# A change to a kernel

A Trainium2 kernel in raw Bass. Each change is traced through the code before it is run; then its result is given, and at the end why.

## The inputs

From the reference program:

~~~python
kernel_name = 'mk_conv_preact_d1_conv_nchw128_4cbdc0'
_drawn_inputs = setup_inputs
def setup_inputs(seed: int = 0):
    np.random.seed(seed)
    _w = jnp.asarray
    def _rec_inputs():
        import jax
        import jax.numpy as jnp
        _gk = jax.random.key(seed)
        x = -9.26e-05 + 0.9999 * jax.random.normal(jax.random.fold_in(_gk, 1), (32, 128, 96, 96), jnp.float32)
        return x
    x = _rec_inputs()
    def _L0_conv_setup():
        import jax, jax.numpy as jnp
        import numpy as np
        from jax import lax
        K = 3
        PAD = (K - 1) // 2
        def _conv1x1(x, w, b):
            return jnp.einsum('nchw,oc->nohw', x, w) + b[None, :, None, None]
        key = jax.random.key(seed)
        ks = jax.random.split(key, 8)
        N, C, H, W = (32, 128, 96, 96)
        m = 4
        Cm = C // m
        planes = 128
        x = jax.random.normal(ks[0], (N, C, H, W), jnp.float32)
        w1 = jax.random.normal(ks[1], (Cm, C), jnp.float32) * 0.05
        b1 = jax.random.normal(ks[2], (Cm,), jnp.float32) * 0.05
        wk = jax.random.normal(ks[3], (Cm,), jnp.float32) * 0.05
        bk = jax.random.normal(ks[4], (Cm,), jnp.float32) * 0.05
        b_adap = jax.random.normal(ks[5], (Cm,), jnp.float32) * 0.05
        w_fuse = jax.random.normal(ks[6], (planes, Cm), jnp.float32) * 0.05
        b_fuse = jax.random.normal(ks[7], (planes,), jnp.float32) * 0.05
        return {'x': x, 'w1': w1, 'b1': b1, 'wk': wk, 'bk': bk, 'b_adap': b_adap, 'w_fuse': w_fuse, 'b_fuse': b_fuse}
    _L0_conv_all = _L0_conv_setup()
    _L0_conv_in = {k: v for k, v in _L0_conv_all.items() if k in ('w1', 'b1', 'wk', 'bk', 'b_adap', 'w_fuse', 'b_fuse', )}
    del _L0_conv_all
    return {
        "x": x,
        "L0_conv_w1": _L0_conv_in["w1"],
        "L0_conv_b1": _L0_conv_in["b1"],
        "L0_conv_wk": _L0_conv_in["wk"],
        "L0_conv_bk": _L0_conv_in["bk"],
        "L0_conv_b_adap": _L0_conv_in["b_adap"],
        "L0_conv_w_fuse": _L0_conv_in["w_fuse"],
        "L0_conv_b_fuse": _L0_conv_in["b_fuse"],
    }
def setup_inputs(seed=0):
    import zlib
    import numpy as np
    out = dict(_drawn_inputs(seed))
    spreads = {}
    factors = {'L0_conv_b_adap': 3.937}
    for name, (base, spread) in spreads.items():
        noise = np.random.default_rng([zlib.crc32(name.encode()), seed]).standard_normal(out[name].shape)
        drawn = base * np.exp(spread * noise) if base else spread * noise
        out[name] = jnp.asarray(drawn.astype(out[name].dtype))
    for name, factor in factors.items():
        out[name] = (out[name] * factor).astype(out[name].dtype)
    return out
~~~

## The kernel

This version passes the check below.

~~~python
import numpy as np
import concourse.bass as bass
from concourse import mybir
from contextlib import ExitStack
N, C, HGT, WID = 32, 128, 96, 96
PIX = HGT * WID
CM = 32
P = 128
GROUP = C // 32
EPS = 1e-5
TAPS = 9
CHUNKS = P // CM
CROWS = HGT // CHUNKS
CPIX = CROWS * WID
FROWS, FW = CROWS + 2, WID + 2
THIRDS = 3
TPIX = PIX // THIRDS
BLK = HGT // 3
AUNITS = [(0, 5), (5, 4), (9, 4), (13, 4), (17, 4), (21, 5)]
NA = len(AUNITS)
BROWS = 4
NB = CROWS // BROWS
BPIX = BROWS * WID
BANK = 512
CU = 2 * BANK
NC = PIX // CU
NX = 4
SETS = P // 32
HEAD, REST = 0, 1
SLOTS = 4
LAST, TSLOT = 2, 3
POOL_ADDS = (4, 7)
def dve_adds(u):
    return u - sum(v < u for v in POOL_ADDS)
def conv_kernel(nc, x_d, w1_d, vec_d, wf_d, const_d, out_d):
    f32, f32r, bf16 = mybir.dt.float32, mybir.dt.float32r, mybir.dt.bfloat16
    ALU, ACT, AX = mybir.AluOpType, mybir.ActivationFunctionType, mybir.AxisListType
    ctx = ExitStack()
    with ctx:
        def sb(name, shape, dt=f32):
            return ctx.enter_context(nc.sbuf_tensor(name, shape, dt))
        def sem(name):
            return ctx.enter_context(nc.semaphore(name))
        x_sb = sb("x_sb", [P, NX, PIX])
        f_sb = sb("f_sb", [P, FROWS, FW])
        fields = [sb(f"fields{i}", [P, CPIX], f32r) for i in range(2)]
        heads = [sb(f"heads{i}", [P, BPIX], f32r) for i in range(2)]
        z_sb = sb("z_sb", [P, 2, BANK])
        squares = sb("squares", [P, TPIX // 2], bf16)
        pairs = sb("pairs", [P, TPIX // 2])
        tapw = [[sb(f"tapw{i}{h}", [P, CHUNKS * P], f32r) for h in range(2)] for i in range(2)]
        w1_sb = sb("w1_sb", [P, P])
        w1_fold = sb("w1_fold", [P, 2, P])
        wf_sb = sb("wf_sb", [P, CHUNKS, P])
        tapsel = sb("tapsel", [P, P])
        const_sb = sb("const_sb", [P, 2 * P + 6])
        group_avg = const_sb[:, 0:P]
        slotmask = const_sb[:, P:2 * P]
        restmask = const_sb[:, 2 * P:2 * P + 1]
        minus_half = const_sb[:, 2 * P + 1:2 * P + 2]
        badap_mask = const_sb[:, 2 * P + 2:2 * P + 3]
        one_half_more = const_sb[:, 2 * P + 3:2 * P + 4]
        per_pixel = const_sb[:, 2 * P + 4:2 * P + 5]
        vec_sb = sb("vec_sb", [P, 5])
        b1, wk, bk, badap, bfuse = (vec_sb[:, i:i + 1] for i in range(5))
        tapcols = sb("tapcols", [P, 3, 32])
        zbias = sb("zbias", [P, 1])
        badap0 = sb("badap0", [P, 1])
        stats = sb("stats", [P, 2, THIRDS, 3])
        pooled = sb("pooled", [P, 2, TAPS + 1])
        fbias = sb("fbias", [P, 2])
        gates = sb("gates", [P, 2, TAPS])
        warm = sb("warm", [P, 1])
        sm = sb("sm", [P, 24])
        var_eps = sb("var_eps", [P, 1])
        ab_ps = [ctx.enter_context(nc.psum_tensor(f"ab_ps{i}", [P, BANK], f32)) for i in range(3)]
        c_ps = [ctx.enter_context(nc.psum_tensor(f"c_ps{i}", [P, 2, BANK], f32)) for i in range(2)]
        small_ps = ctx.enter_context(nc.psum_tensor("small_ps", [P, BANK], f32))
        mean_ps, var_ps = small_ps[:, 0:1], small_ps[:, 1:2]
        gate_ps = small_ps[:, 2:2 + TAPS + 1]
        zb_ps = small_ps[:, 16:17]
        w_loaded = sem("w_loaded")
        warm_zeroed = sem("warm_zeroed")
        wf_zeroed = sem("wf_zeroed")
        wf_loaded = sem("wf_loaded")
        tapcols_zeroed = sem("tapcols_zeroed")
        ready_dve = sem("ready_dve")
        ready_pool = sem("ready_pool")
        zb_summed = sem("zb_summed")
        x_loaded = [[sem(f"x_loaded{b}{t}") for t in range(THIRDS)] for b in range(NX)]
        x_stored = [[sem(f"x_stored{b}{t}") for t in range(THIRDS)] for b in range(NX)]
        pairs_ready = sem("pairs_ready")
        squared = sem("squared")
        summed = sem("summed")
        maxed = sem("maxed")
        pool_step = sem("pool_step")
        mean_own = sem("mean_own")
        mean_summed = sem("mean_summed")
        mean_ready = sem("mean_ready")
        spread_own = sem("spread_own")
        var_summed = sem("var_summed")
        var_ready = sem("var_ready")
        fold_ready = sem("fold_ready")
        gates_summed = sem("gates_summed")
        fbias_ready = sem("fbias_ready")
        gates_ready = sem("gates_ready")
        tapsel_ready = sem("tapsel_ready")
        tapw_summed = sem("tapw_summed")
        tapw_head = sem("tapw_head")
        tapw_rest = sem("tapw_rest")
        ab_summed = sem("ab_summed")
        f_ready = sem("f_ready")
        edges_zeroed = sem("edges_zeroed")
        head_ready = sem("head_ready")
        fields_ready = sem("fields_ready")
        c_summed = sem("c_summed")
        c_added = sem("c_added")
        c_copied = sem("c_copied")
        c_pool_added = sem("c_pool_added")
        class Img:
            def __init__(self, it, k):
                self.it, self.k = it, k
                self.buf, self.par = k % NX, k % 2
            def __add__(self, d):
                return Img(self.it, self.k + d)
            def n(self, per, more):
                if isinstance(self.it, int):
                    return (NX * self.it + self.k) * per + more
                assert self.k * per + more > 0
                return self.it * (NX * per) + (self.k * per + more)
            def use(self, more):
                if isinstance(self.it, int):
                    return 16 * (self.it + self.k // NX + more)
                assert self.k // NX + more > 0
                return self.it * 16 + 16 * (self.k // NX + more)
            def dram(self, ap, t):
                if isinstance(self.it, int):
                    return ap[NX * self.it + self.k, :, t * TPIX:(t + 1) * TPIX]
                return ap[bass.ds(self.it * NX + self.k, 1), :, t * TPIX:(t + 1) * TPIX].rearrange(
                    "o c w -> (o c) w")
        def wait(eng, s, value):
            if not isinstance(value, int) or value > 0:
                eng.wait_ge(s, value)
        def xt(img, t):
            return x_sb[:, img.buf, t * TPIX:(t + 1) * TPIX]
        def run_slots(eng, slot, first=2):
            trips = (N - 4) // NX
            for s in range(-2, first):
                slot(Img(0, s), s)
            with eng.Fori(0, trips) as it:
                for j in range(first, first + NX):
                    slot(Img(it, j), None)
            for s in range(first + trips * NX, N + 1):
                slot(Img(0, s), s)
        def fold_at(s):
            return (3, 4, 5) if s == 0 else (2, 4, 5) if s == 1 else (0, 2, 3)
        def has(s, d):
            return s is None or 0 <= s + d < N
        block = ctx.enter_context(nc.Block())
        @block.sync
        def _(sp):
            def load(img, t):
                wait(sp, x_stored[img.buf][t], img.use(0))
                sp.dma_start(xt(img, t), img.dram(x_d, t)).then_inc(x_loaded[img.buf][t], 16)
            for n in range(2):
                for t in range(THIRDS):
                    load(Img(0, n), t)
                if n == 0:
                    sp.dma_start(const_sb[:], const_d).then_inc(w_loaded, 16)
                    sp.dma_start(vec_sb[:], vec_d).then_inc(w_loaded, 16)
                    sp.dma_start(w1_sb[:], w1_d).then_inc(w_loaded, 16)
                    sp.wait_ge(wf_zeroed, 1)
                    for q in range(CHUNKS):
                        sp.dma_start(wf_sb[q * CM:(q + 1) * CM, q, :], wf_d).then_inc(wf_loaded, 16)
            def slot(img, s):
                if has(s, 3) and (s is None or s > -2):
                    for t in range(THIRDS):
                        load(img + 3, t)
            run_slots(sp, slot, first=1)
            for img in range(N - NX, N):
                for t in range(THIRDS):
                    sp.wait_ge(x_stored[img % NX][t], 16 * (img // NX + 1))
        @block.gpsimd
        def _(pool):
            nc.gpsimd.memset(f_sb[:], 0.0).then_inc(ready_pool, 1)
            def pair(img, t):
                third = xt(img, t)
                wait(pool, x_loaded[img.buf][t], img.use(1))
                wait(pool, summed, img.n(THIRDS, t))
                nc.gpsimd.tensor_tensor(pairs[:], third[:, 0:TPIX // 2], third[:, TPIX // 2:TPIX],
                                        ALU.add).then_inc(pairs_ready, 1)
            STEPS = 15
            def then(ins, img, k):
                ins.then_inc(pool_step, 1)
                pool.wait_ge(pool_step, img.n(STEPS, k))
            def fold_means(img):
                st = stats[:, img.par]
                wait(pool, squared, img.n(6, 6))
                wait(pool, summed, img.n(THIRDS, THIRDS))
                then(nc.gpsimd.tensor_tensor(sm[:, 0:3], st[:, 0, :], st[:, 1, :], ALU.add), img, 1)
                then(nc.gpsimd.tensor_tensor(sm[:, 20:23], sm[:, 0:3], st[:, 2, :], ALU.add), img, 2)
                nc.gpsimd.tensor_tensor(sm[:, 4:5], sm[:, 20:21], per_pixel, ALU.mult).then_inc(mean_own, 1)
                then(nc.gpsimd.tensor_tensor(sm[:, 3:4], sm[:, 21:22], sm[:, 22:23], ALU.add), img, 3)
                pool.wait_ge(mean_own, img.n(1, 1))
                then(nc.gpsimd.tensor_tensor(sm[:, 5:6], sm[:, 3:4], per_pixel, ALU.mult), img, 4)
                then(nc.gpsimd.tensor_tensor(sm[:, 6:7], sm[:, 4:5], x_sb[:, img.buf, 0:1], ALU.subtract),
                     img, 5)
                then(nc.gpsimd.tensor_tensor(sm[:, 7:8], sm[:, 6:7], sm[:, 6:7], ALU.mult), img, 6)
                then(nc.gpsimd.tensor_tensor(sm[:, 8:9], sm[:, 5:6], sm[:, 7:8], ALU.subtract), img, 7)
            def fold_spread(img):
                pool.wait_ge(mean_ready, img.n(1, 1))
                then(nc.gpsimd.tensor_tensor(sm[:, 9:10], sm[:, 4:5], pooled[:, img.par, TAPS:TAPS + 1],
                                             ALU.subtract), img, 8)
                then(nc.gpsimd.tensor_tensor(sm[:, 10:11], sm[:, 9:10], sm[:, 9:10], ALU.mult), img, 9)
                nc.gpsimd.tensor_tensor(sm[:, 11:12], sm[:, 8:9], sm[:, 10:11], ALU.add
                                        ).then_inc(spread_own, 1)
            def fold_weights(img):
                pool.wait_ge(var_ready, img.n(1, 1))
                v, r0, rstd = var_eps[:], sm[:, 12:13], sm[:, 16:17]
                then(nc.gpsimd.tensor_tensor(r0, v, minus_half, ALU.pow), img, 10)
                then(nc.gpsimd.tensor_tensor(sm[:, 17:18], v, minus_half, ALU.mult), img, 11)
                then(nc.gpsimd.tensor_tensor(sm[:, 13:14], r0, r0, ALU.mult), img, 12)
                then(nc.gpsimd.tensor_tensor(sm[:, 14:15], sm[:, 13:14], sm[:, 17:18], ALU.mult), img, 13)
                then(nc.gpsimd.tensor_tensor(sm[:, 15:16], sm[:, 14:15], one_half_more, ALU.add), img, 14)
                then(nc.gpsimd.tensor_tensor(rstd, r0, sm[:, 15:16], ALU.mult), img, 15)
                wait(pool, ab_summed, (img + -2).n(NA + NB, NA))
                nc.gpsimd.tensor_tensor(w1_fold[:, img.par, :], w1_sb[:], rstd.to_broadcast([P, P]),
                                        ALU.mult).then_inc(fold_ready, 1)
            def place_gates(img):
                wait(pool, gates_ready, img.n(1, 1))
                wait(pool, tapw_summed, img.n(1, 0))
                g = gates[:, img.par, :]
                sel = tapsel[:, :].rearrange("p (c j r) -> p c j r", c=SETS, j=SLOTS)
                msk = slotmask.rearrange("p (c j r) -> p c j r", c=SETS, j=SLOTS)
                rows = 2 * CHUNKS
                nc.gpsimd.tensor_tensor(sel[:, :, 0:LAST, :], msk[:, :, 0:LAST, :],
                                        g[:, 0:TAPS - 1].rearrange("p (c j r) -> p c j r", c=SETS, r=1
                                                                   ).to_broadcast([P, SETS, LAST, rows]),
                                        ALU.mult).then_inc(tapsel_ready, 1)
                nc.gpsimd.tensor_tensor(sel[:, :, LAST, :], msk[:, :, LAST, :],
                                        g[:, TAPS - 1:TAPS].rearrange("p (c r) -> p c r", c=1
                                                                      ).to_broadcast([P, SETS, rows]),
                                        ALU.mult).then_inc(tapsel_ready, 1)
            def pool_add(img, k):
                u = POOL_ADDS[k]
                wait(pool, c_copied, img.n(len(POOL_ADDS), k + 1))
                part = x_sb[:, img.buf, u * CU:(u + 1) * CU].rearrange("p (b w) -> p b w", b=2)
                nc.gpsimd.tensor_tensor(part, z_sb[:], part, ALU.add).then_inc(c_pool_added, 1)
            def slot(img, s):
                done, fold, later = img + -1, img + 1, img + 2
                if s == -1:
                    pair(fold, 2)
                    pool.wait_ge(w_loaded, 48)
                    nc.gpsimd.tensor_tensor(badap0[:], badap, badap_mask, ALU.mult).then_inc(ready_pool, 1)
                    fold_means(fold)
                    fold_spread(fold)
                    fold_weights(fold)
                    nc.gpsimd.tensor_copy(tapsel[:], slotmask).then_inc(ready_pool, 1)
                    pool.wait_ge(ready_pool, 3)
                    pair(later, 0)
                    pair(later, 1)
                    return
                if has(s, 0):
                    place_gates(img)
                if s == 0:
                    pair(fold, 2)
                    fold_means(fold)
                    fold_spread(fold)
                    fold_weights(fold)
                    pair(later, 0)
                    return
                if s == 1:
                    pair(fold, 1)
                if has(s, 1):
                    pair(fold, 2)
                    fold_means(fold)
                if has(s, 2):
                    pair(later, 0)
                if has(s, 1):
                    fold_spread(fold)
                if has(s, -1):
                    pool_add(done, 0)
                if has(s, 1):
                    fold_weights(fold)
                if has(s, 2):
                    pair(later, 1)
                if has(s, -1):
                    pool_add(done, 1)
            run_slots(pool, slot)
        @block.scalar
        def _(act):
            act.wait_ge(warm_zeroed, 1)
            nc.scalar.activation(warm[:], warm[:], ACT.Square)
            def square(img, t, h):
                if h == 0:
                    wait(act, x_loaded[img.buf][t], img.use(1))
                wait(act, squared, img.n(2 * THIRDS, 2 * t + h))
                half = xt(img, t)[:, h * (TPIX // 2):(h + 1) * (TPIX // 2)]
                nc.scalar.activation(squares[:], half, ACT.Square, bias=x_sb[:, img.buf, 0:1], scale=-1.0,
                                     accum_out=stats[:, img.par, t, 1 + h:2 + h]).then_inc(squared, 1)
            def total(img, t):
                act.wait_ge(pairs_ready, img.n(THIRDS, t + 1))
                nc.scalar.activation(pairs[:], pairs[:], ACT.Copy,
                                     accum_out=stats[:, img.par, t, 0:1]).then_inc(summed, 1)
            def take_f(img, u):
                r, n = AUNITS[u]
                if u == 0:
                    act.wait_ge(fbias_ready, img.n(1, 1))
                act.wait_ge(ab_summed, img.n(NA + NB, u + 1))
                nc.scalar.activation(f_sb[:, r:r + n, 1:1 + WID],
                                     ab_ps[u % 3][:, 0:n * WID].rearrange("p (r w) -> p r w", w=WID),
                                     ACT.Relu, bias=fbias[:, img.par:img.par + 1]).then_inc(f_ready, 1)
            def head(img, u):
                act.wait_ge(ab_summed, img.n(NA + NB, NA + u + 1))
                wait(act, fields_ready, img.n(NB, u - 1))
                nc.scalar.activation(heads[u % 2][:], ab_ps[(NA + u) % 3][:, 0:BPIX],
                                     ACT.Copy).then_inc(head_ready, 1)
            def copy_c(img, k):
                u = POOL_ADDS[k]
                act.wait_ge(c_summed, img.n(NC, u + 1))
                wait(act, c_pool_added, img.n(len(POOL_ADDS), k))
                nc.scalar.activation(z_sb[:], c_ps[(img.k + u) % 2][:], ACT.Identity,
                                     bias=zbias[:]).then_inc(c_copied, 1)
            def store(img, t):
                u = NC // THIRDS * (t + 1)
                if u > dve_adds(u):
                    wait(act, c_pool_added, img.n(len(POOL_ADDS), u - dve_adds(u)))
                wait(act, c_added, img.n(dve_adds(NC), dve_adds(u)))
                act.dma_start(img.dram(out_d, t), xt(img, t)).then_inc(x_stored[img.buf][t], 16)
            def tap_head(img):
                act.wait_ge(tapw_summed, img.n(1, 1))
                nc.scalar.activation(tapw[img.par][HEAD][:], small_ps[:], ACT.Copy).then_inc(tapw_head, 1)
            def slot(img, s):
                done, later = img + -1, img + 2
                def takes(us):
                    if has(s, 0):
                        for u in us:
                            take_f(img, u)
                def heads_of(u):
                    if has(s, 0):
                        head(img, u)
                def squares_of(t, h):
                    if has(s, 1 if t == 2 else 2):
                        square(img + 1 if t == 2 else later, t, h)
                def totals(t):
                    if has(s, 1 if t == 2 else 2):
                        total(img + 1 if t == 2 else later, t)
                def copies(k):
                    if has(s, -1):
                        copy_c(done, k)
                def stores(t):
                    if has(s, -1):
                        store(done, t)
                if s == -1:
                    squares_of(2, 0)
                    squares_of(2, 1)
                    totals(2)
                    for t in (0, 1):
                        squares_of(t, 0)
                        squares_of(t, 1)
                    return
                if s == 0:
                    act.wait_ge(ready_dve, 3)
                    act.wait_ge(ready_pool, 1)
                    takes([0, 1])
                    total(img + 1, 0)
                    takes([2, 3])
                    squares_of(2, 0)
                    takes([4])
                    total(img + 1, 1)
                    takes([5])
                    tap_head(img)
                    squares_of(2, 1)
                    heads_of(0)
                    totals(2)
                    heads_of(1)
                    heads_of(2)
                    squares_of(0, 0)
                    heads_of(3)
                    squares_of(0, 1)
                    heads_of(4)
                    heads_of(5)
                    squares_of(1, 0)
                    squares_of(1, 1)
                    return
                if s == 1:
                    takes([0, 1, 2, 3])
                    total(img + 1, 0)
                    squares_of(2, 0)
                    takes([4, 5])
                    stores(0)
                    tap_head(img)
                    total(img + 1, 1)
                    heads_of(0)
                    copies(0)
                    squares_of(2, 1)
                    heads_of(1)
                    totals(2)
                    heads_of(2)
                    stores(1)
                    squares_of(0, 0)
                    squares_of(0, 1)
                    heads_of(3)
                    copies(1)
                    totals(0)
                    heads_of(4)
                    squares_of(1, 0)
                    squares_of(1, 1)
                    heads_of(5)
                    stores(2)
                    totals(1)
                    return
                takes([0])
                squares_of(2, 0)
                takes([1])
                squares_of(2, 1)
                takes([2, 3])
                totals(2)
                takes([4, 5])
                stores(0)
                if has(s, 0):
                    tap_head(img)
                heads_of(0)
                copies(0)
                squares_of(0, 0)
                heads_of(1)
                squares_of(0, 1)
                heads_of(2)
                stores(1)
                totals(0)
                heads_of(3)
                squares_of(1, 0)
                copies(1)
                heads_of(4)
                squares_of(1, 1)
                heads_of(5)
                stores(2)
                totals(1)
            run_slots(act, slot)
        @block.vector
        def _(dve):
            nc.vector.memset(warm[:], 0.0).then_inc(warm_zeroed, 1)
            nc.vector.memset(wf_sb[:], 0.0).then_inc(wf_zeroed, 1)
            nc.vector.memset(tapcols[:], 0.0).then_inc(tapcols_zeroed, 1)
            for bank in ab_ps:
                last = nc.vector.memset(bank[:], 0.0)
            last.then_inc(ready_dve, 1)
            def weights():
                dve.wait_ge(w_loaded, 48)
                dve.wait_ge(tapcols_zeroed, 1)
                cols = tapcols[:, :, :].rearrange("p j (l q h) -> p j l q h", l=SLOTS, q=CHUNKS)
                for j in range(3):
                    for q in range(CHUNKS):
                        rows = slice(q * CM, (q + 1) * CM)
                        nc.vector.tensor_copy(cols[rows, j, j, q, :], vec_sb[rows, 1:2].to_broadcast([CM, 2]))
                        last = nc.vector.tensor_copy(cols[rows, j, TSLOT, q, :],
                                                     vec_sb[rows, 2:3].to_broadcast([CM, 2]))
                last.then_inc(ready_dve, 1)
                dve.wait_ge(zb_summed, 1)
                nc.vector.tensor_tensor(zbias[:], zb_ps, bfuse, ALU.add).then_inc(ready_dve, 1)
                dve.wait_ge(ready_dve, 3)
            def block_max(img, k):
                t, a = k // 3, k % 3
                if a == 0:
                    wait(dve, x_loaded[img.buf][t], img.use(1))
                if k == 0:
                    wait(dve, gates_summed, img.n(1, -1))
                blocks = xt(img, t).rearrange("p (h a w) -> p h a w", h=BLK, a=3)
                nc.vector.tensor_reduce(pooled[:, img.par, k:k + 1], blocks[:, :, a, :],
                                        AX.XY, ALU.max).then_inc(maxed, 1)
            def zero_edge(img, first):
                dve.wait_ge(f_ready, img.n(NA, 1 if first else NA))
                edge = f_sb[0:CM, 0, 1:1 + WID] if first else f_sb[P - CM:P, FROWS - 1, 1:1 + WID]
                nc.vector.memset(edge, 0.0).then_inc(edges_zeroed, 1)
            def take_mean(img):
                dve.wait_ge(mean_summed, img.n(1, 1))
                nc.vector.tensor_copy(pooled[:, img.par, TAPS:TAPS + 1], mean_ps).then_inc(mean_ready, 1)
            def take_var(img):
                dve.wait_ge(var_summed, img.n(1, 1))
                nc.vector.tensor_scalar(var_eps[:], var_ps, EPS, None, ALU.add).then_inc(var_ready, 1)
            def take_gates(img):
                bias = fbias[:, img.par:img.par + 1]
                dve.wait_ge(gates_summed, img.n(1, 1))
                nc.vector.scalar_tensor_tensor(bias, gate_ps[:, TAPS:TAPS + 1], -1.0, b1, ALU.mult,
                                               ALU.add).then_inc(fbias_ready, 1)
                dve.wait_ge(fbias_ready, img.n(1, 1))
                wait(dve, tapsel_ready, (img + -2).n(2, 2))
                nc.vector.tensor_scalar(gates[:, img.par, :], gate_ps[:, 0:TAPS], bias, 0.0, ALU.add,
                                        ALU.max).then_inc(gates_ready, 1)
            def tap_rest(img):
                dve.wait_ge(tapw_head, img.n(1, 1))
                nc.vector.tensor_tensor(tapw[img.par][REST][:], small_ps[:], tapw[img.par][HEAD][:],
                                        ALU.subtract).then_inc(tapw_rest, 1)
            def split(img, u):
                dve.wait_ge(head_ready, img.n(NB, u + 1))
                nc.vector.scalar_tensor_tensor(fields[img.par][:, u * BPIX:(u + 1) * BPIX], heads[u % 2][:],
                                               restmask, ab_ps[(NA + u) % 3][:, 0:BPIX], ALU.mult,
                                               ALU.add).then_inc(fields_ready, 1)
            def add(img, u):
                dve.wait_ge(c_summed, img.n(NC, u + 1))
                part = x_sb[:, img.buf, u * CU:(u + 1) * CU].rearrange("p (b w) -> p b w", b=2)
                nc.vector.scalar_tensor_tensor(part, c_ps[(img.k + u) % 2][:], zbias[:], part, ALU.add,
                                               ALU.add).then_inc(c_added, 1)
            def slot(img, s):
                done, later = img + -1, img + 2
                def adds(us):
                    if has(s, -1):
                        for u in us:
                            add(done, u)
                def splits(u):
                    if has(s, 0):
                        split(img, u)
                def maxima(ks):
                    for k in ks:
                        if has(s, 1 if k >= 6 else 2):
                            block_max(img + 1 if k >= 6 else later, k)
                if s == -1:
                    maxima([6, 7, 8])
                    weights()
                    take_mean(img + 1)
                    take_var(img + 1)
                    maxima([0, 1])
                    take_gates(img + 1)
                    maxima([2, 3, 4, 5])
                    return
                adds([0])
                if has(s, 0):
                    zero_edge(img, True)
                maxima([6])
                adds([1, 2])
                maxima([7])
                adds([3])
                maxima([8])
                if has(s, 0):
                    tap_rest(img)
                    zero_edge(img, False)
                for u in range(NB):
                    splits(u)
                    if u in (1, 2, 4):
                        adds([4 + u])
                    if has(s, 1):
                        for step, after in zip((take_mean, take_var, take_gates), fold_at(s)):
                            if u == after:
                                step(img + 1)
                    maxima([u])
            run_slots(dve, slot)
        @block.tensor
        def _(pe):
            def bias_product():
                pe.wait_ge(wf_loaded, 16 * CHUNKS)
                pe.wait_ge(ready_pool, 2)
                nc.tensor.matmul(zb_ps, wf_sb[:, 0, :], badap0[:], start=True, stop=True
                                 ).then_inc(zb_summed, 1)
                pe.wait_ge(ready_dve, 3)
            def unit_free(img, u):
                if u >= 3 and u - 3 < NA:
                    pe.wait_ge(f_ready, img.n(NA, u - 2))
                elif u >= 3:
                    pe.wait_ge(fields_ready, img.n(NB, u - 2 - NA))
                else:
                    wait(pe, fields_ready, img.n(NB, u - 2))
            def conv_a(img, u):
                r, n = AUNITS[u]
                if u == 0:
                    pe.wait_ge(fold_ready, img.n(1, 1))
                unit_free(img, u)
                for q in range(CHUNKS):
                    lo, hi = max(CROWS * q + r - 1, 0), min(CROWS * q + r - 1 + n, HGT)
                    at = (lo - (CROWS * q + r - 1)) * WID
                    last = nc.tensor.matmul(ab_ps[u % 3][q * CM:(q + 1) * CM, at:at + (hi - lo) * WID],
                                            w1_fold[:, img.par, 0:CM], x_sb[:, img.buf, lo * WID:hi * WID],
                                            start=True, stop=True)
                last.then_inc(ab_summed, 1)
            def taps_b(img, u):
                unit_free(img, NA + u)
                pe.wait_ge(f_ready, img.n(NA, min(u + 2, NA)))
                if u == 0:
                    pe.wait_ge(edges_zeroed, img.n(2, 1))
                if u == NB - 1:
                    pe.wait_ge(edges_zeroed, img.n(2, 2))
                for j in range(3):
                    for c in range(SETS):
                        kh, kw = (2 * c + j) // 3, (2 * c + j) % 3
                        rows, first = BROWS, 0
                        if j == LAST:
                            kh, kw, rows, first = 2, 2, 1, c
                        at = BROWS * u + first + kh
                        last = nc.tensor.matmul(
                            ab_ps[(NA + u) % 3][32 * c:32 * c + 32, first * WID:(first + rows) * WID],
                            tapcols[:, j, :], f_sb[:, at:at + rows, kw:kw + WID],
                            start=(j == 0), stop=(j == LAST))
                last.then_inc(ab_summed, 1)
            def conv_c(img, u):
                if u == 0:
                    pe.wait_ge(fields_ready, img.n(NB, NB))
                    pe.wait_ge(tapw_rest, img.n(1, 1))
                if u - 2 in POOL_ADDS:
                    pe.wait_ge(c_copied, img.n(len(POOL_ADDS), POOL_ADDS.index(u - 2) + 1))
                elif u >= 2:
                    pe.wait_ge(c_added, img.n(dve_adds(NC), dve_adds(u - 1)))
                elif NC + u - 2 in POOL_ADDS:
                    wait(pe, c_copied, img.n(len(POOL_ADDS), 0))
                else:
                    wait(pe, c_added, img.n(dve_adds(NC), u - 1))
                for h in range(2):
                    a = u * CU + h * BANK
                    while a < u * CU + (h + 1) * BANK:
                        q = a // CPIX
                        b = min((q + 1) * CPIX, u * CU + (h + 1) * BANK)
                        o = a - u * CU - h * BANK
                        for part in (HEAD, REST):
                            last = nc.tensor.matmul(c_ps[(img.k + u) % 2][:, h, o:o + b - a],
                                                    tapw[img.par][part][:, q * P:(q + 1) * P],
                                                    fields[img.par][:, a - q * CPIX:b - q * CPIX],
                                                    start=(part == HEAD), stop=(part == REST))
                        a = b
                last.then_inc(c_summed, 1)
            def sum_mean(img):
                pe.wait_ge(mean_own, img.n(1, 1))
                wait(pe, gates_ready, img.n(1, 0))
                wait(pe, tapw_rest, img.n(1, 0))
                nc.tensor.matmul(mean_ps, group_avg, sm[:, 4:5], start=True, stop=True
                                 ).then_inc(mean_summed, 1)
            def sum_var(img):
                pe.wait_ge(spread_own, img.n(1, 1))
                nc.tensor.matmul(var_ps, group_avg, sm[:, 11:12], start=True, stop=True
                                 ).then_inc(var_summed, 1)
            def sum_gates(img):
                pe.wait_ge(fold_ready, img.n(1, 1))
                pe.wait_ge(maxed, img.n(THIRDS, THIRDS))
                nc.tensor.matmul(gate_ps, w1_fold[:, img.par, :], pooled[:, img.par, :], start=True,
                                 stop=True).then_inc(gates_summed, 1)
            def sum_tapw(img):
                pe.wait_ge(tapsel_ready, img.n(2, 2))
                nc.tensor.matmul(small_ps[:], tapsel[:], wf_sb[:, :, :].rearrange("p q o -> p (q o)"),
                                 start=True, stop=True).then_inc(tapw_summed, 1)
            def slot(img, s):
                done = img + -1
                def a(u):
                    if has(s, 0):
                        conv_a(img, u)
                def b(u):
                    if has(s, 0):
                        taps_b(img, u)
                def c(u):
                    if has(s, -1):
                        conv_c(done, u)
                if s == -1:
                    bias_product()
                a(0)
                a(1)
                c(0)
                a(2)
                c(1)
                a(3)
                c(2)
                a(4)
                c(3)
                a(5)
                if has(s, 0):
                    sum_tapw(img)
                for u in range(NB):
                    b(u)
                    if has(s, 1):
                        for step, after in zip((sum_mean, sum_var, sum_gates), fold_at(s)):
                            if u == after:
                                step(img + 1)
                    if u < NB - 1:
                        c(4 + u)
            run_slots(pe, slot)
def constants():
    k = np.arange(P)
    out = np.zeros((P, 2 * P + 6), np.float32)
    out[:, 0:P] = (k[:, None] // GROUP == k[None, :] // GROUP) / GROUP
    for c in range(SETS):
        for j in range(SLOTS):
            for q in range(CHUNKS):
                at = P + 32 * c + 8 * j + 2 * q
                out[q * CM:(q + 1) * CM, at:at + 2] = 1.0
    out[:, 2 * P] = -(k % 2)
    out[:, 2 * P + 1] = -0.5
    out[:, 2 * P + 2] = k < CM
    out[:, 2 * P + 3] = 1.5
    out[:, 2 * P + 4:] = 1.0 / PIX
    return out
def kernel(x, L0_conv_w1, L0_conv_b1, L0_conv_wk, L0_conv_bk, L0_conv_b_adap, L0_conv_w_fuse,
           L0_conv_b_fuse):
    import concourse.bacc as _bacc
    from concourse.bass_utils import run_bass_kernel_spmd as _run
    rep = [np.tile(np.asarray(v), CHUNKS) for v in (L0_conv_b1, L0_conv_wk, L0_conv_bk, L0_conv_b_adap)]
    arrays = {
        "x_in": np.ascontiguousarray(x).reshape(N, C, PIX),
        "w1_in": np.ascontiguousarray(np.tile(np.asarray(L0_conv_w1).T, (1, CHUNKS))),
        "vec_in": np.ascontiguousarray(np.stack([*rep, np.asarray(L0_conv_b_fuse)], axis=1)),
        "wf_in": np.ascontiguousarray(np.asarray(L0_conv_w_fuse).T),
        "const_in": constants(),
    }
    nc = _bacc.Bacc("TRN2", target_bir_lowering=False, num_devices=1)
    aps = [nc.dram_tensor(n, a.shape, mybir.dt.from_np(a.dtype), kind="ExternalInput").ap()
           for n, a in arrays.items()]
    out = nc.dram_tensor("x_out", (N, C, PIX), mybir.dt.float32, kind="ExternalOutput").ap()
    conv_kernel(nc, *aps, out)
    r = _run(nc, [arrays], core_ids=[0])
    return r.results[0]["x_out"].reshape(N, C, HGT, WID)
~~~

## The check

Each version is built for the chip and then run in the instruction-level simulator with its race detector on. The run must end, and the outputs must be finite and agree with the reference within bounds. A version can fail by a data race, a semaphore race, a deadlock, NaN or inf, wrong values, a read of memory that it has not written, or a refusal by the build. The simulator fills memory that was never written with NaN and refuses most reads of bytes that still belong to an earlier tile. The race detector takes semaphore waits and drains, with what follows from them, as order. Queue order serves between TensorE's matmuls and transposes, except in the row-tile case below; on another engine it does not order a compute instruction's write after an earlier compute instruction's read, whatever the distance. It also counts as data races, when nothing orders them, two engines on one PSUM bank and 32-partition quadrant, reads included; two matmuls from different row tiles of one tiling mode into one bank and quadrant; and two Pool instructions in which different Q7 cores both read or both write the same 16 partitions, the cores being counted from each operand's start partition. A wait on an engine's compute instruction covers its earlier compute instructions. Most reads of SBUF or PSUM bytes last written under another tensor's name are refused, padding included.

## Change 1, to the kernel above

~~~diff
--- before.py
+++ after.py
@@ -29,7 +29,8 @@
 HEAD, REST = 0, 1
 SLOTS = 4
 LAST, TSLOT = 2, 3
-POOL_ADDS = (4, 7)
+POOL_ADDS = (1, 4)
+MAXIMA_AT = ([0], [], [1], [], [], [2], [3], [4], [5], [6], [7], [8])
 def dve_adds(u):
     return u - sum(v < u for v in POOL_ADDS)
 def conv_kernel(nc, x_d, w1_d, vec_d, wf_d, const_d, out_d):
@@ -152,10 +153,14 @@
                     slot(Img(it, j), None)
             for s in range(first + trips * NX, N + 1):
                 slot(Img(0, s), s)
-        def fold_at(s):
-            return (3, 4, 5) if s == 0 else (2, 4, 5) if s == 1 else (0, 2, 3)
         def has(s, d):
             return s is None or 0 <= s + d < N
+        def fold_at(s):
+            return (9, 10, 11) if s == 0 else (6, 8, 9) if s == 1 else (2, 4, 7)
+        def tapw_at(s):
+            return max(9, fold_at(s)[2])
+        def c_unit(v):
+            return {1: 0, 2: 1, 3: 2, 4: 3, 6: 4, 7: 5, 8: 6, 9: 7, 10: 8}.get(v)
         block = ctx.enter_context(nc.Block())
         @block.sync
         def _(sp):
@@ -248,44 +253,44 @@
                 nc.gpsimd.tensor_tensor(part, z_sb[:], part, ALU.add).then_inc(c_pool_added, 1)
             def slot(img, s):
                 done, fold, later = img + -1, img + 1, img + 2
-                if s == -1:
-                    pair(fold, 2)
+                def pairs_of(t):
+                    if has(s, 2):
+                        pair(later, t)
+                if s == -2:
+                    pairs_of(0)
+                    pairs_of(1)
+                    pairs_of(2)
                     pool.wait_ge(w_loaded, 48)
                     nc.gpsimd.tensor_tensor(badap0[:], badap, badap_mask, ALU.mult).then_inc(ready_pool, 1)
+                    return
+                if s == -1:
                     fold_means(fold)
                     fold_spread(fold)
                     fold_weights(fold)
                     nc.gpsimd.tensor_copy(tapsel[:], slotmask).then_inc(ready_pool, 1)
                     pool.wait_ge(ready_pool, 3)
-                    pair(later, 0)
-                    pair(later, 1)
+                    pairs_of(0)
+                    pairs_of(1)
                     return
+                if s == 0:
+                    pair(fold, 2)
                 if has(s, 0):
                     place_gates(img)
-                if s == 0:
-                    pair(fold, 2)
+                if s == 1:
+                    pool_add(done, 0)
+                if has(s, 1):
                     fold_means(fold)
-                    fold_spread(fold)
-                    fold_weights(fold)
-                    pair(later, 0)
-                    return
-                if s == 1:
-                    pair(fold, 1)
-                if has(s, 1):
-                    pair(fold, 2)
-                    fold_means(fold)
-                if has(s, 2):
-                    pair(later, 0)
+                pairs_of(0)
                 if has(s, 1):
                     fold_spread(fold)
-                if has(s, -1):
+                if has(s, -1) and s != 1:
                     pool_add(done, 0)
                 if has(s, 1):
                     fold_weights(fold)
-                if has(s, 2):
-                    pair(later, 1)
+                pairs_of(1)
                 if has(s, -1):
                     pool_add(done, 1)
+                pairs_of(2)
             run_slots(pool, slot)
         @block.scalar
         def _(act):
@@ -340,11 +345,11 @@
                     if has(s, 0):
                         head(img, u)
                 def squares_of(t, h):
-                    if has(s, 1 if t == 2 else 2):
-                        square(img + 1 if t == 2 else later, t, h)
+                    if has(s, 2):
+                        square(later, t, h)
                 def totals(t):
-                    if has(s, 1 if t == 2 else 2):
-                        total(img + 1 if t == 2 else later, t)
+                    if has(s, 2):
+                        total(later, t)
                 def copies(k):
                     if has(s, -1):
                         copy_c(done, k)
@@ -352,10 +357,7 @@
                     if has(s, -1):
                         store(done, t)
                 if s == -1:
-                    squares_of(2, 0)
-                    squares_of(2, 1)
-                    totals(2)
-                    for t in (0, 1):
+                    for t in range(THIRDS):
                         squares_of(t, 0)
                         squares_of(t, 1)
                     return
@@ -364,78 +366,55 @@
                     act.wait_ge(ready_pool, 1)
                     takes([0, 1])
                     total(img + 1, 0)
-                    takes([2, 3])
-                    squares_of(2, 0)
-                    takes([4])
+                    takes([2, 3, 4])
                     total(img + 1, 1)
                     takes([5])
-                    tap_head(img)
-                    squares_of(2, 1)
+                    squares_of(0, 0)
                     heads_of(0)
-                    totals(2)
+                    total(img + 1, 2)
                     heads_of(1)
+                    squares_of(0, 1)
                     heads_of(2)
-                    squares_of(0, 0)
+                    squares_of(1, 0)
                     heads_of(3)
-                    squares_of(0, 1)
-                    heads_of(4)
-                    heads_of(5)
-                    squares_of(1, 0)
-                    squares_of(1, 1)
-                    return
-                if s == 1:
-                    takes([0, 1, 2, 3])
-                    total(img + 1, 0)
-                    squares_of(2, 0)
-                    takes([4, 5])
-                    stores(0)
-                    tap_head(img)
-                    total(img + 1, 1)
-                    heads_of(0)
-                    copies(0)
-                    squares_of(2, 1)
-                    heads_of(1)
-                    totals(2)
-                    heads_of(2)
-                    stores(1)
-                    squares_of(0, 0)
-                    squares_of(0, 1)
-                    heads_of(3)
-                    copies(1)
                     totals(0)
                     heads_of(4)
-                    squares_of(1, 0)
                     squares_of(1, 1)
                     heads_of(5)
-                    stores(2)
-                    totals(1)
+                    tap_head(img)
+                    squares_of(2, 0)
+                    squares_of(2, 1)
                     return
                 takes([0])
+                squares_of(0, 0)
+                takes([1, 2])
+                copies(0)
+                takes([3])
+                if s == 1:
+                    total(img + 1, 1)
+                squares_of(0, 1)
+                takes([4, 5])
+                if s == 1:
+                    total(img + 1, 2)
+                stores(0)
+                totals(0)
+                heads_of(0)
+                squares_of(1, 0)
+                copies(1)
+                heads_of(1)
+                squares_of(1, 1)
+                heads_of(2)
+                totals(1)
+                stores(1)
+                heads_of(3)
                 squares_of(2, 0)
-                takes([1])
-                squares_of(2, 1)
-                takes([2, 3])
-                totals(2)
-                takes([4, 5])
-                stores(0)
                 if has(s, 0):
                     tap_head(img)
-                heads_of(0)
-                copies(0)
-                squares_of(0, 0)
-                heads_of(1)
-                squares_of(0, 1)
-                heads_of(2)
-                stores(1)
-                totals(0)
-                heads_of(3)
-                squares_of(1, 0)
-                copies(1)
                 heads_of(4)
-                squares_of(1, 1)
+                squares_of(2, 1)
                 heads_of(5)
                 stores(2)
-                totals(1)
+                totals(2)
             run_slots(act, slot)
         @block.vector
         def _(dve):
@@ -503,46 +482,37 @@
                                                ALU.add).then_inc(c_added, 1)
             def slot(img, s):
                 done, later = img + -1, img + 2
-                def adds(us):
-                    if has(s, -1):
-                        for u in us:
-                            add(done, u)
-                def splits(u):
-                    if has(s, 0):
-                        split(img, u)
                 def maxima(ks):
-                    for k in ks:
-                        if has(s, 1 if k >= 6 else 2):
-                            block_max(img + 1 if k >= 6 else later, k)
+                    if has(s, 2):
+                        for k in ks:
+                            block_max(later, k)
+                if s == -2:
+                    maxima(range(TAPS))
+                    weights()
+                    return
                 if s == -1:
-                    maxima([6, 7, 8])
-                    weights()
                     take_mean(img + 1)
                     take_var(img + 1)
                     maxima([0, 1])
                     take_gates(img + 1)
-                    maxima([2, 3, 4, 5])
+                    maxima(range(2, TAPS))
                     return
-                adds([0])
-                if has(s, 0):
-                    zero_edge(img, True)
-                maxima([6])
-                adds([1, 2])
-                maxima([7])
-                adds([3])
-                maxima([8])
-                if has(s, 0):
-                    tap_rest(img)
-                    zero_edge(img, False)
-                for u in range(NB):
-                    splits(u)
-                    if u in (1, 2, 4):
-                        adds([4 + u])
+                for v in range(NA + NB):
+                    if has(s, 0):
+                        if v >= NA:
+                            split(img, v - NA)
+                        if v in (0, NA - 1):
+                            zero_edge(img, v == 0)
+                    u = c_unit(v)
+                    if has(s, -1) and u is not None and u not in POOL_ADDS:
+                        add(done, u)
+                    maxima(MAXIMA_AT[v])
                     if has(s, 1):
-                        for step, after in zip((take_mean, take_var, take_gates), fold_at(s)):
-                            if u == after:
+                        for step, at in zip((take_mean, take_var, take_gates), fold_at(s)):
+                            if v == at:
                                 step(img + 1)
-                    maxima([u])
+                    if has(s, 0) and v == tapw_at(s):
+                        tap_rest(img)
             run_slots(dve, slot)
         @block.tensor
         def _(pe):
@@ -618,7 +588,7 @@
             def sum_mean(img):
                 pe.wait_ge(mean_own, img.n(1, 1))
                 wait(pe, gates_ready, img.n(1, 0))
-                wait(pe, tapw_rest, img.n(1, 0))
+                wait(pe, tapw_rest, img.n(1, -1))
                 nc.tensor.matmul(mean_ps, group_avg, sm[:, 4:5], start=True, stop=True
                                  ).then_inc(mean_summed, 1)
             def sum_var(img):
@@ -630,8 +600,10 @@
                 pe.wait_ge(maxed, img.n(THIRDS, THIRDS))
                 nc.tensor.matmul(gate_ps, w1_fold[:, img.par, :], pooled[:, img.par, :], start=True,
                                  stop=True).then_inc(gates_summed, 1)
-            def sum_tapw(img):
+            def sum_tapw(img, fold):
                 pe.wait_ge(tapsel_ready, img.n(2, 2))
+                if fold:
+                    pe.wait_ge(gates_ready, img.n(1, 2))
                 nc.tensor.matmul(small_ps[:], tapsel[:], wf_sb[:, :, :].rearrange("p q o -> p (q o)"),
                                  start=True, stop=True).then_inc(tapw_summed, 1)
             def slot(img, s):
@@ -647,26 +619,19 @@
                         conv_c(done, u)
                 if s == -1:
                     bias_product()
-                a(0)
-                a(1)
-                c(0)
-                a(2)
-                c(1)
-                a(3)
-                c(2)
-                a(4)
-                c(3)
-                a(5)
-                if has(s, 0):
-                    sum_tapw(img)
-                for u in range(NB):
-                    b(u)
+                for v in range(NA + NB):
+                    if v < NA:
+                        a(v)
+                    else:
+                        b(v - NA)
+                    if c_unit(v) is not None:
+                        c(c_unit(v))
                     if has(s, 1):
-                        for step, after in zip((sum_mean, sum_var, sum_gates), fold_at(s)):
-                            if u == after:
+                        for step, at in zip((sum_mean, sum_var, sum_gates), fold_at(s)):
+                            if v == at:
                                 step(img + 1)
-                    if u < NB - 1:
-                        c(4 + u)
+                    if has(s, 0) and v == tapw_at(s):
+                        sum_tapw(img, has(s, 1))
             run_slots(pe, slot)
 def constants():
     k = np.arange(P)
~~~

### Trace

1. Hunks in order.
 - `POOL_ADDS = (1, 4)`: Pool adds c units 1 and 4 (`z_sb`, `c_ps`, `x_sb`, `c_copied`, `c_pool_added`, `c_added`). `MAXIMA_AT` is new, 12 entries.
 - `fold_at` is in v units 0..11; `tapw_at` and `c_unit` are new.
 - Pool slot: slot -2 pairs all of image 0 and makes `badap0`; pairs now all belong to image s+2, with third 2 at the slot's end.
 - ACT slot: squares and totals all belong to image s+2; `tap_head` moves to the heads; `copies` are earlier.
 - DVE slot: one loop over v; `weights()` in slot -2; `tap_rest` after `take_gates`.
 - PE: `sum_mean` waits `tapw_rest` n(1,-1); `sum_tapw` waits `gates_ready` n(1,2) when folding; one loop over v.

2. Counts of c units. NC=9, so DVE adds 0,2,3,5,6,7,8: `dve_adds(9)`=7. `conv_c`: u=2 waits 1 add (unit 0); u=3 waits `c_copied` 1 (unit 1); u=4 waits `dve_adds(3)`=2 (0,2); u=5 waits 3 (0,2,3); u=6 waits `c_copied` 2; u=7 waits 4 (through 5); u=8 waits 5 (through 6). For u=0, `NC + u - 2`=7 is not in POOL_ADDS, so it waits 7k-1, which covers unit 7 of the previous image; its bank (k-1+7)%2 equals k%2. u=1 waits 7k, covering unit 8. Every reuse of a `c_ps` bank pair is ordered.

3. Stores. u=3: c_added 2 and c_pool_added 1; u=6: 4 and 2; u=9: 7 and 2. Units 0..2, 3..5 and 6..8 are the thirds (3072 = 3·1024). `z_sb` is reused after `wait(act, c_pool_added, img.n(2, k))`. Closed.

4. Can `small_ps` be touched by two engines? The order in slot k is mean, var, gates of k+1, then tapw of k.
 - `sum_mean(k+1)` waits `tapw_rest` (k+1)-1 = k, so tapw of k-1 was read by DVE, which itself waited `tapw_head` (ACT).
 - `sum_var` follows `spread_own`, which follows `mean_ready`; `sum_gates` follows `fold_ready`, which follows `var_ready`.
 - `sum_tapw(k)` waits `gates_ready` k+2, after both DVE reads of `gate_ps`.
 - Slot 31 passes fold=False: the last users are the reads of tapw(30), and `conv_c(30, 0)` at v=1 waits `tapw_rest` 31 before v=9.
 - `zb_ps` is read by DVE before the PE's `ready_dve` 3.
 The Trainium skill's PSUM page makes same bank and quadrant access by two engines an error, and each pair here has a semaphore.

5. Are the maxima complete before `sum_gates`? `maxed` gets 9 per image, but the wait is `img.n(THIRDS, THIRDS)`, 3 per image, so it is weak. All maxima of k+1 now issue on DVE in slot k-1 (image 0 in slot -2), before `take_var(k+1)`. `sum_gates` waits `fold_ready`, Pool waited `var_ready`, and a wait on an engine's compute instruction covers its earlier compute instructions. The overwrite of `pooled[par]` by image k+2 waits `gates_summed` k+1, covering image k. Closed.

6. `stats` parity: ACT squares of k+2 overwrite what `fold_means(k)` read. The first square in slot k stands after `takes([0])`, which waits `fbias_ready(k)`, itself after `fold_ready(k)` on Pool. Slot 0 has takes first too; slot -1 writes parity 1 for the first time. Ordered. Pixel 0 as square bias and in `fold_means` is read by slot k-1; DVE unit 0 of image k writes in slot k+1 after `c_summed`.

7. Start. Pool slot -2: pair(0,0); pair(0,1) waits summed 1; ACT slot -2 runs the general list, squares and totals(0),(1),(2) interleaved, so it advances. `badap0` makes `ready_pool` 2. PE slot -1 `bias_product` waits that and `wf_loaded`. DVE slot -2 `weights()` waits `zb_summed`, makes `ready_dve` 3. No cycle. `wf_zeroed` was signalled earlier. Slot -1 uses fold (2,4,7), with `tapw_rest` -1 skipped by `wait`; after `bias_product` the PE does only mean, var and gates.

8. Slot 0. Pool ended slot -1 with pair(1,1), waiting summed 4: ACT total(1,0) after takes 0,1. Then pair(1,2) waits 5: total(1,1) after take 4. Next `place_gates(0)`, `fold_means(1)` (summed 6: total(1,2) after head 0; squared 12 from slot -1), then pair(2,0). ACT reaches heads 1..3, total(2,0) needs pair(2,0), which precedes `fold_spread(1)`. PE v=9 mean, DVE v=9 `take_mean` after split 3, v=10 var, v=11 gates and tapw. ACT `tap_head` stands after head 5, before which DVE split 5 needs nothing more. Pool then does pair(2,1) on summed 7 and stops at pair(2,2), waiting summed 8.

9. Slot 1, where Pool is still in slot 0's tail. ACT: take 0, square, takes 1,2, copy 0 (PE c(1) at v=2, after c(0) which waits `tapw_rest(0)`), take 3, total(2,1) gives 8; pair(2,2) runs; takes 4,5; total(2,2) gives 9. Pool `place_gates(1)`, `pool_add(0,0)`, then `fold_means(2)` on 9. ACT store 0, total(3,0), head 0 and copy 1 need PE v=6 b(0) and c(4), both before `sum_mean(2)`. PE v=8 c(6) waits copy 1, which precedes head 1. total(3,1) needs pair(3,1) after `fold_weights(2)`, after DVE v=8 `take_var`; that needs head 2, which stands before total(3,1). Store 1 needs `pool_add(0,1)`, next on Pool. Head 3 then frees DVE v=9, `take_gates(2)`, `sum_tapw(1)`, `tap_head` before head 4. No cycle.

10. Middle slot k, fold (2,4,7). PE v=2 `sum_mean(k+1)` waits Pool's `fold_means(k+1)`, whose squares and totals ended in slot k-1. Copy 0 needs c(1), issued before `sum_mean`; PE v=4 c(3) needs copy 0. `sum_var` needs `fold_spread`, after pair(k+2,0), whose x was loaded into the buffer stored in slot k-1. Store 0 needs `pool_add` 0 after `fold_spread`. `sum_gates` at v=7 needs `fold_weights`, on `take_var` at v=4. Total(k+2,1) follows pair 1; `tap_head` precedes head 4 and `tap_rest` at v=9 follows split 3. It runs.

11. Last slots. Slot 30 has no image 32: pairs, squares and maxima are off through `has(s, 2)`; folds of 31 run. Slot 32: c units, two copies, two Pool adds, stores; PE waits depend only on these.

12. Other reuse. `tapw[par]` is overwritten after `tapw_summed(k)`, which follows `conv_c(k-2)` on the PE. `gates[par]` waits `tapsel_ready(k-2)`, `tapsel` waits `tapw_summed`, `w1_fold` waits `ab_summed`. `fbias[par]` was read by takes of k-2, and DVE waited all six `f_ready` of k-2 at `zero_edge`. Pool's `sm` columns keep their `pool_step` waits, STEPS stays 15. `n` in the loop, smallest k is 1 for `done`: 7-1 is positive. Operands and shapes are unchanged.

13. Weighing: no unordered access, cycle or wrong count appeared. The riskiest new access is the tapw matmul over all of `small_ps` after the next image's fold; `pe.wait_ge(gates_ready, img.n(1, 2))` and the `tapw_rest` wait close it. Second is the Pool tail pair(2,2) across slots 0 and 1, closed by `total(img + 1, 1)` before stores(0). The forecast is a pass.

Verdict before the run: it passes the check (chance of passing: 91 in 100).

### Result

The version passed the check.

## Why change 1 passed

A near version deadlocked:

~~~text
DeadlockException: Deadlock detected!
simulate(): machine quiescent with 14 timeline(s) still parked — deadlock:
  Core 0: ACT waits for PE, PE waits for DVE, DVE waits for ACT.
  The program has branches, so an instruction said to be still to come may never run.
  Core 0: ACT is stuck at I-992 (Activation, kernel.py:337): tapw_summed (Sem148) is 1 and must be >= 2. PE I-2636 (Matmult, kernel.py:607) would add 1, but PE is stuck at it; 6 more instructions would add to it.
[cut]
~~~

From that version to this one:

~~~diff
--- before.py
+++ after.py
@@ -157,5 +157,5 @@
             return s is None or 0 <= s + d < N
         def fold_at(s):
-            return (9, 10, 11) if s == 0 else (6, 8, 10) if s == 1 else (2, 4, 7)
+            return (9, 10, 11) if s == 0 else (6, 8, 9) if s == 1 else (2, 4, 7)
         def tapw_at(s):
             return max(9, fold_at(s)[2])
~~~

The place where the near version breaks is slot 1, between `tap_head` on ACT, `sum_tapw` on PE and `take_gates` on DVE. ACT issues `tap_head(img)` after `heads_of(3)` and before `heads_of(4)`. `sum_tapw(1)` waits `pe.wait_ge(gates_ready, img.n(1, 2))`, which is 3, so it needs `take_gates(2)`.

The passing line is `(6, 8, 9) if s == 1`. DVE then takes the gates at v=9, after `split(img, 3)`, which needs only head 3. `tapw_at(1)` is 9, PE issues the matmul, and ACT goes on to head 4.

The near version has `(6, 8, 10)`. DVE reaches `take_gates(2)` only after `split(img, 4)` at v=10, which waits for head 4. ACT issues head 4 only after `tap_head(1)`, which waits for `sum_tapw(1)`.

Its message fits: ACT stuck with `tapw_summed` at 1 and needing 2, PE stuck at the matmul that would add 1, and "PE waits for DVE, DVE waits for ACT". The DVE instruction is in the cut part; it is likely `split(img, 4)`.

The deciding rule is queue order: each engine issues its listed instructions in order, so a wait must not need, through the other engines, something listed behind it on its own engine.

On a chip. No chip run of this version is shown, and a pass in the simulator leaves that open.

The trace in hindsight. The forecast was right. Step 9 decided it: "Head 3 then frees DVE v=9, take_gates(2), sum_tapw(1), tap_head before head 4" is exactly the order the near version breaks.

Step 1 is false in two phrases. "pairs now all belong to image s+2": slot 0 also runs `pair(fold, 2)`, image s+1. "squares and totals all belong to image s+2": slots 0 and 1 keep `total(img + 1, ...)`, image s+1. Steps 8 and 9 use the right images. Two later phrases are too wide, without effect on the forecast. In step 9 only head 0 and copy 1 need b(0) and c(4); store 0 needs c units 0 to 2 added, and total(3,0) needs pair(3,0). In step 11 the PE in slot 32 also waits for `fields_ready`, `tapw_rest` and `c_added` counts that slot 31 makes.

Step 13 ranks the `small_ps` reuse and the Pool tail highest; the near version's deadlock shows that the v index of `take_gates` in slot 1 was at least as tight. The pass settles, for the simulator, the weak `maxed` count of step 5 and the handover in steps 8 and 9.

To carry over. When a change re-times steps in a software-pipelined kernel with hand-written semaphores, walk each special start-up slot separately: check that the step producing an awaited value stands, on its own queue, before anything that needs work listed behind the waiter.
